# A change to a kernel

A Trainium2 kernel in Tile for eight cores. Each change is traced through the code before it is run; then its result is given, and at the end why.

## The inputs

From the reference program:

~~~python
kernel_name = 'mk_flamingo_gated_d2_seqx_r8_370c61'
~~~

The reference program's inputs, by name, type and shape, before any split over the cores:

~~~text
x: bfloat16 [64, 64, 128]
ctx_1024: bfloat16 [64, 64, 128]
g_xattn: bfloat16 [2]
g_ffn: bfloat16 [2]
L0_xattn_wq_w: bfloat16 [128, 128]
L0_xattn_wq_b: bfloat16 [128]
L0_xattn_wk_w: bfloat16 [128, 128]
L0_xattn_wk_b: bfloat16 [128]
L0_xattn_wv_w: bfloat16 [128, 128]
L0_xattn_wv_b: bfloat16 [128]
L0_xattn_wo_w: bfloat16 [128, 128]
L0_xattn_wo_b: bfloat16 [128]
L0_ffn_Wg: bfloat16 [128, 8]
L0_ffn_W1: bfloat16 [8, 128, 256]
L0_ffn_W2: bfloat16 [8, 128, 256]
L0_ffn_W3: bfloat16 [8, 256, 128]
L1_xattn_w_sim: bfloat16 [384]
L1_xattn_b_sim: bfloat16 [1]
L1_xattn_W_qv: bfloat16 [512, 128]
L1_xattn_b_qv: bfloat16 [128]
L1_ffn_Wg: bfloat16 [8, 128]
L1_ffn_bg: bfloat16 [8]
L1_ffn_W1: bfloat16 [8, 64, 128]
L1_ffn_W2: bfloat16 [8, 128, 64]
~~~

## The kernel

This version passes the check below.

~~~python
import numpy as np
import concourse.tile as tile
from concourse import bass, mybir
BF = mybir.dt.bfloat16
F16 = mybir.dt.float16
F32 = mybir.dt.float32
AF = mybir.ActivationFunctionType
OP = mybir.AluOpType
AX = mybir.AxisListType
PIECES = [(0, 1), (2, 3)]
def input_shard_spec():
    s = (("core_a", "core_b", "hbm"), None, None)
    return {"x": s, "ctx_1024": s}
def _head_masks():
    d = np.arange(128)
    return np.concatenate([np.stack([((d % 32) // 8 == j) for j in range(4)], 1),
                           np.stack([(d // 8 == h) for h in range(16)], 1)], 1).astype(np.float32)
def kernel(tc: tile.TileContext, ins: dict, outs: list) -> None:
    nc = tc.nc
    out = outs[0]
    mask_d = nc.inline_tensor(_head_masks(), name="mask_d")
    with (
        tc.sbuf_pool(name="w", bufs=1) as W,
        tc.sbuf_pool(name="work", bufs=2) as K,
        tc.psum_pool(name="ps", bufs=2) as PS,
    ):
        def wt(shape, dt, name):
            return W.tile(shape, dt, name=name)
        def kt(shape, dt, name, bufs=2):
            return K.tile(shape, dt, name=name, tag=name, bufs=bufs)
        NB = {"S": 3, "t": 2, "m": 2, "y": 1}
        def bank(tag, shape, dt=F32):
            return PS.tile(list(shape), dt, name="ps_" + tag, tag=tag, bufs=NB[tag])
        x_sb = wt([128, 4, 128], BF, "x_sb")
        c_sb = wt([128, 4, 128], BF, "c_sb")
        w4 = [wt([128, 128], BF, "w4_%d" % i) for i in range(4)]
        msk = wt([128, 20], F32, "msk")
        brow = wt([4, 128], BF, "brow")
        rows = wt([11, 128], BF, "rows")
        gts = wt([128, 4], BF, "gts")
        bgb = wt([128, 8], BF, "bgb")
        W1 = wt([128, 8, 256], BF, "W1")
        W2 = wt([128, 8, 256], BF, "W2")
        W3 = wt([128, 8, 2, 128], BF, "W3")
        Wg0 = wt([128, 8], BF, "Wg0")
        Wqv = wt([128, 4, 128], BF, "Wqv")
        V1 = wt([128, 4, 128], BF, "V1")
        V2 = wt([128, 8, 64], BF, "V2")
        bqv = wt([128, 128], BF, "bqv")
        xv = ins["x"][:, :, :].rearrange("b t d -> (b t) d").rearrange("(i p) d -> p i d", p=128)
        cv = ins["ctx_1024"][:, :, :].rearrange("b t d -> (b t) d").rearrange("(i p) d -> p i d", p=128)
        L0 = "L0_xattn_"
        def identity(dt, name):
            t = wt([128, 128], dt, name)
            nc.gpsimd.memset(t[:], 0.0)
            nc.gpsimd.affine_select(out=t[:], in_=t[:], compare_op=OP.not_equal, fill=1.0, base=0,
                                    pattern=[[-1, 128]], channel_multiplier=1)
            return t
        idp = wt([128, 64], F16, "idp")
        warm = wt([128, 512], BF, "warm")
        nc.vector.memset(warm[:], 0.0)
        wact = wt([128, 1], F32, "wact")
        nc.scalar.activation(wact[:], warm[:, 0:1], AF.Exp)
        nc.sync.dma_start(out=x_sb[:], in_=xv)
        nc.scalar.dma_start(out=w4[0][:], in_=ins[L0 + "wk_w"][:, :])
        nc.sync.dma_start(out=c_sb[:], in_=cv)
        nc.scalar.dma_start(out=w4[2][:], in_=ins[L0 + "wq_w"][:, :])
        nc.sync.dma_start(out=msk[:], in_=mask_d[:, :])
        idb = identity(BF, "idb")
        for i, k in enumerate(["wk_b", "wq_b", "wv_b", "wo_b"]):
            (nc.gpsimd if i < 2 else nc.sync).dma_start(out=brow[i:i + 1, :], in_=ins[L0 + k][:].unsqueeze(0))
        idh = identity(F16, "idh")
        mhalf = wt([128, 2], F32, "mhalf")
        nc.gpsimd.memset(mhalf[:], -0.5)
        Vbd = wt([128, 4, 16, 2, 9], BF, "Vbd")
        nc.vector.memset(Vbd[:], 0.0)
        nc.vector.memset(Vbd[0:64, :, :, 0, 8:9], 1.0)
        nc.vector.memset(Vbd[64:128, :, :, 1, 8:9], 1.0)
        onesh = wt([128, 128], F16, "onesh")
        nc.vector.memset(onesh[:], 1.0)
        Bbd = wt([128, 4, 2], F16, "Bbd")
        ATbd = wt([128, 4, 2, 64], F16, "ATbd")
        nc.vector.memset(ATbd[:], 0.0)
        nc.vector.memset(Bbd[:], 0.0)
        nc.scalar.dma_start(out=w4[1][:], in_=ins[L0 + "wv_w"][:, :])
        nc.scalar.dma_start(out=w4[3][:], in_=ins[L0 + "wo_w"][:, :])
        nc.sync.dma_start(out=Wg0[:], in_=ins["L0_ffn_Wg"][:, :])
        nc.sync.dma_start(out=gts[:, 0:2], in_=ins["g_xattn"][:].unsqueeze(0).to_broadcast([128, 2]))
        nc.sync.dma_start(out=gts[:, 2:4], in_=ins["g_ffn"][:].unsqueeze(0).to_broadcast([128, 2]))
        for q in range(2):
            e = slice(4 * q, 4 * q + 4)
            nc.sync.dma_start(out=W1[:, e, :], in_=ins["L0_ffn_W1"][e].rearrange("e c h -> c e h"))
            nc.sync.dma_start(out=W2[:, e, :], in_=ins["L0_ffn_W2"][e].rearrange("e c h -> c e h"))
            nc.sync.dma_start(out=W3[:, e].rearrange("p e k c -> p (e k) c"),
                              in_=ins["L0_ffn_W3"][e].rearrange("e (k p) c -> p (e k) c", p=128))
        nc.sync.dma_start(out=V1[:], in_=ins["L1_ffn_W1"][:, :, :].rearrange("e r d -> (e r) d").rearrange("(k p) d -> p k d", p=128))
        nc.sync.dma_start(out=V2[:], in_=ins["L1_ffn_W2"][:, :, :].rearrange("e d r -> d e r"))
        nc.sync.dma_start(out=rows[0:3, :], in_=ins["L1_xattn_w_sim"][:].rearrange("(a d) -> a d", d=128))
        nc.sync.dma_start(out=rows[3:11, :], in_=ins["L1_ffn_Wg"][:, :])
        nc.sync.dma_start(out=bqv[:], in_=ins["L1_xattn_b_qv"][:].unsqueeze(0).to_broadcast([128, 128]))
        nc.sync.dma_start(out=bgb[:], in_=ins["L1_ffn_bg"][:].unsqueeze(0).to_broadcast([128, 8]))
        nc.sync.dma_start(out=Wqv[:], in_=ins["L1_xattn_W_qv"][:, :].rearrange("(k p) c -> p k c", p=128))
        idf = identity(F32, "idf")
        for b in range(2):
            s = slice(64 * b, 64 * b + 64)
            nc.gpsimd.tensor_copy(idp[s, :], idh[s, s])
        wp = bank("t", (128, 512))
        for i in range(8):
            nc.tensor.matmul(wp[:], warm[:, 0:128], warm[:], start=True, stop=True)
        tg = wt([128, 4], F32, "tg")
        bc = wt([128, 4], F32, "bc")
        bcb = wt([128, 4], BF, "bcb")
        wT = [wt([128, 128], BF, "wT_%d" % i) for i in range(4)]
        def wtrans(i, ev):
            p = bank("t", (128, 128), BF)
            nc.tensor.transpose(p[:], w4[i][:], idb[:])
            ev(wT[i][:], p[:])
        cT = wt([128, 512], BF, "cT")
        KT = wt([128, 512], F16, "KT")
        def prep_k():
            wtrans(0, nc.scalar.copy)
            wtrans(2, nc.scalar.copy)
            p = bank("t", (128, 512), BF)
            for i in range(4):
                nc.tensor.transpose(p[:, i * 128:(i + 1) * 128], c_sb[:, i, :], idb[:])
            nc.scalar.copy(cT[:], p[:])
            p = bank("t", (128, 4), BF)
            nc.tensor.transpose(p[:], brow[:], idb[0:4, 0:4])
            nc.vector.tensor_copy(bc[:], p[:])
            nc.gpsimd.tensor_copy(bcb[:], bc[:])
            p = bank("m", (128, 512))
            nc.tensor.matmul(p[:], wT[0][:], cT[:], start=True, stop=True)
            nc.scalar.activation(KT[:], p[:], AF.Identity, bias=bc[:, 0:1])
        def prep_v():
            wtrans(1, nc.vector.tensor_copy)
            wtrans(3, nc.vector.tensor_copy)
            p = bank("m", (128, 4, 16, 8))
            for i in range(4):
                nc.tensor.matmul(p[:, i].rearrange("p h d -> p (h d)"), cT[:, i * 128:(i + 1) * 128], wT[1][:], start=True, stop=True)
            for b in range(2):
                s = slice(64 * b, 64 * b + 64)
                nc.vector.tensor_copy(Vbd[s, :, :, b, 0:8], p[s])
        xr = wt([128, 4, 128], F32, "xr")
        def prep_xr():
            nc.scalar.activation(tg[:], gts[:], AF.Tanh)
            p = bank("m", (128, 128))
            nc.tensor.matmul(p[:], bcb[:, 2:3].to_broadcast([128, 128]), wT[3][:], start=True, stop=False)
            nc.tensor.matmul(p[:], bcb[:, 3:4].to_broadcast([128, 128]), idb[:], start=False, stop=True)
            t = kt([128, 128], F32, "t_b")
            nc.scalar.activation(t[:], p[:], AF.Copy, scale=tg[:, 0:1])
            for i in range(4):
                nc.gpsimd.tensor_tensor(xr[:, i, :], t[:], x_sb[:, i, :], OP.add)
        def layernorm(src, name, nt):
            st = kt([128, nt, 6], F32, "ln_st")
            mv = kt([128, nt, 2], F32, "ln_mv")
            for i in range(nt):
                nc.vector.bn_stats(st[:, i, :], src[i])
                nc.vector.bn_aggr(mv[:, i, :], st[:, i, :])
            ve = kt([128, nt], F32, "ln_ve")
            nc.vector.tensor_scalar(ve[:], mv[:, :, 1], 1e-5, None, OP.add)
            rs = kt([128, nt], F32, "ln_rs")
            nc.gpsimd.tensor_tensor(rs[:], ve[:], mhalf[:, 0:nt], OP.pow)
            y = kt([128, nt, 128], F16, name)
            for i in range(nt):
                nc.vector.tensor_scalar(y[:, i, :], src[i], mv[:, i, 0:1], rs[:, i:i + 1], OP.subtract, OP.mult)
            return y
        def transposed(y, name, nt, ev):
            p = bank("t", (128, nt * 128), F16)
            for i in range(nt):
                nc.tensor.transpose(p[:, i * 128:(i + 1) * 128], y[:, i, :], idh[:])
            r = kt([128, nt * 128], F16, name)
            ev(r[:], p[:])
            return r, p
        def route(lg, nt):
            t8 = kt([128, nt, 8], F32, "rt_t8")
            for i in range(nt):
                nc.vector.max(t8[:, i, :], lg[:, i, :])
            a = kt([128, nt, 8], F32, "rt_a")
            c = kt([128, nt, 8], F32, "rt_c")
            sh = [128, nt, 8]
            d = kt([128, nt], F32, "rt_d")
            nc.vector.tensor_tensor(d[:], t8[:, :, 0], t8[:, :, 1], OP.add)
            for i in range(nt):
                nc.vector.tensor_scalar(a[:, i, :], lg[:, i, :], t8[:, i, 1:2], 0.5, OP.is_ge, OP.mult)
            nc.vector.scalar_tensor_tensor(c[:], d[:].unsqueeze(2).to_broadcast(sh), -0.5, lg[:], OP.mult, OP.add)
            th = kt([128, nt, 8], F32, "rt_th")
            nc.scalar.activation(th[:], c[:], AF.Tanh)
            C = kt([128, nt, 8], F16, "rt_C")
            nc.vector.scalar_tensor_tensor(C[:], th[:], 1.0, a[:], OP.add, OP.mult)
            return C
        x1 = wt([128, 4, 128], F32, "x1")
        def attn_q(ts):
            nt = len(ts)
            n = nt * 128
            xn = layernorm([x_sb[:, t, :] for t in ts], "xn", nt)
            xT, _ = transposed(xn, "xT", nt, nc.vector.tensor_copy)
            p = bank("m", (128, n))
            nc.tensor.matmul(p[:], wT[2][:], xT[:], start=True, stop=True)
            Q = kt([128, n], F16, "Q")
            nc.scalar.activation(Q[:], p[:], AF.Identity, bias=bc[:, 1:2])
            Qm = kt([128, 4, n], F16, "Qm")
            for j in range(4):
                nc.vector.tensor_scalar(Qm[:, j, :], Q[:], msk[:, j:j + 1], None, OP.mult)
            return Qm
        def attn_s(ts, Qm):
            nt = len(ts)
            Ps = []
            for g in range(4):
                S = bank("S", (128, nt, 256))
                r = slice(32 * g, 32 * g + 32)
                for i, t in enumerate(ts):
                    for b in range(2):
                        nc.tensor.matmul(
                            S[64 * b:64 * b + 64, i, :],
                            KT[r, t * 128 + b * 64:t * 128 + b * 64 + 64],
                            Qm[r, :, i * 128 + b * 64:i * 128 + b * 64 + 64],
                            start=True, stop=True)
                P = kt([128, nt, 256], BF, "P", bufs=8)
                nc.scalar.activation(P[:], S[:], AF.Exp, scale=float(1 / np.sqrt(8.0)))
                Ps.append(P)
            return Ps
        def attn_o(ts, Ps):
            nt = len(ts)
            at = kt([64, 2 * nt, 128], F16, "at")
            for i, t in enumerate(ts):
                O = bank("m", (64, 16, 2, 9))
                for h in range(16):
                    nc.tensor.matmul(O[:, h].rearrange("p b n -> p (b n)"),
                                     Ps[h // 4][:, i, 64 * (h % 4):64 * (h % 4) + 64],
                                     Vbd[:, t, h].rearrange("p b n -> p (b n)"),
                                     start=True, stop=True)
                rs = kt([64, 16, 2], F32, "rs")
                nc.vector.reciprocal(rs[:], O[:, :, :, 8])
                nc.vector.tensor_tensor(
                    at[:, 2 * i:2 * i + 2, :].rearrange("p b (h d) -> p h b d", d=8),
                    O[:, :, :, 0:8], rs[:].unsqueeze(3).to_broadcast([64, 16, 2, 8]), OP.mult)
            p = bank("t", (128, nt * 128), F16)
            for b in range(2 * nt):
                nc.tensor.transpose(p[:, 64 * b:64 * b + 64], at[:, b, :], idh[0:64, 0:64])
            aT = kt([128, nt * 128], F16, "aT")
            nc.scalar.copy(aT[:], p[:])
            p = bank("m", (128, nt, 128))
            for i in range(nt):
                nc.tensor.matmul(p[:, i], aT[:, i * 128:(i + 1) * 128], wT[3][:], start=True, stop=True)
            s = slice(ts[0], ts[0] + nt)
            nc.vector.scalar_tensor_tensor(x1[:, s, :], p[:], tg[:, 0:1], xr[:, s, :], OP.mult, OP.add)
        def ffn0_pre(ts):
            nt = len(ts)
            y = layernorm([x1[:, t, :] for t in ts], "hn", nt)
            hT, _ = transposed(y, "hT", nt, nc.vector.tensor_copy)
            p = bank("m", (128, nt, 8))
            for i in range(nt):
                nc.tensor.matmul(p[:, i], hT[:, i * 128:(i + 1) * 128], Wg0[:], start=True, stop=True)
            lg = kt([128, nt, 8], F32, "lg")
            nc.vector.tensor_copy(lg[:], p[:])
            return y, hT, route(lg, nt)
        x2 = wt([128, 4, 128], F32, "x2")
        def ffn0(ts, hn, hT, C):
            nt = len(ts)
            n = nt * 128
            ne = 4 // nt
            eu = 2 // nt
            ss = []
            for e0 in range(0, 8, eu):
                h = bank("S", (128, eu, 2, n))
                for f in range(eu):
                    for k in range(2):
                        nc.tensor.matmul(h[:, f, k], W1[:, e0 + f, k * 128:(k + 1) * 128], hT[:], start=True, stop=True)
                s = kt([128, eu, 2, n], BF, "s", bufs=16)
                nc.scalar.activation(s[:], h[:], AF.Silu)
                ss.append(s)
            dgc = kt([128, nt, 8, 128], F16, "dgc")
            xc = kt([128, 8, n], F16, "xc")
            for e0 in range(0, 8, ne):
                for i in range(nt):
                    nc.gpsimd.tensor_tensor(dgc[:, i, e0:e0 + ne], idh[:].unsqueeze(1).to_broadcast([128, ne, 128]),
                                            C[:, i, e0:e0 + ne].unsqueeze(2).to_broadcast([128, ne, 128]), OP.mult)
                cb = bank("t", (128, ne, n))
                for i in range(nt):
                    for k in range(ne):
                        nc.tensor.matmul(cb[:, k, i * 128:(i + 1) * 128], hn[:, i, :], dgc[:, i, e0 + k],
                                         start=True, stop=True)
                nc.scalar.copy(xc[:, e0:e0 + ne], cb[:])
            y = bank("y", (128, nt, 128))
            for e0 in range(0, 8, eu):
                g = bank("m", (128, eu, 2, n))
                for f in range(eu):
                    for k in range(2):
                        nc.tensor.matmul(g[:, f, k], W2[:, e0 + f, k * 128:(k + 1) * 128], xc[:, e0 + f, :], start=True, stop=True)
                m = kt([128, eu, 2, n], BF, "mm", bufs=3)
                nc.vector.tensor_tensor(m[:], ss[e0 // eu][:], g[:], OP.mult)
                for f in range(eu):
                    e = e0 + f
                    for i in range(nt):
                        for k in range(2):
                            nc.tensor.matmul(y[:, i], m[:, f, k, i * 128:(i + 1) * 128], W3[:, e, k, :],
                                             start=(e == 0 and i == 0 and k == 0), stop=(e == 7 and k == 1),
                                             skip_group_check=True)
            for i, t in enumerate(ts):
                nc.vector.scalar_tensor_tensor(x2[:, t, :], y[:, i], tg[:, 2:3], x1[:, t, :], OP.mult, OP.add)
        V1T = wt([128, 4, 128], BF, "V1T")
        V2T = wt([128, 4, 128], BF, "V2T")
        rcol = wt([128, 11], F32, "rcol")
        rcolb = wt([128, 11], BF, "rcolb")
        tbq = wt([128, 128], F32, "tbq")
        tg2 = wt([128, 1], F32, "tg2")
        bgf = wt([128, 8], F32, "bgf")
        def late_weights():
            p = bank("t", (128, 4, 128), BF)
            for i in range(4):
                nc.tensor.transpose(p[:, i, :], V1[:, i, :], idb[:])
            nc.scalar.copy(V1T[:], p[:])
            p = bank("t", (128, 4, 128), BF)
            for i in range(4):
                nc.tensor.transpose(p[:, i, :], V2[:, 2 * i:2 * i + 2, :].rearrange("p e r -> p (e r)"), idb[:])
            nc.scalar.copy(V2T[:], p[:])
            p = bank("t", (128, 11), BF)
            nc.tensor.transpose(p[:], rows[:], idb[0:11, 0:11])
            nc.scalar.copy(rcol[:], p[:])
            nc.gpsimd.tensor_copy(rcolb[:], rcol[:])
            nc.gpsimd.tensor_scalar(tbq[:], bqv[:], tg[:, 1:2], 1.0, OP.mult, OP.mult)
            nc.gpsimd.tensor_scalar(tg2[:], tg[:, 3:4], 2.0, 1.0, OP.mult, OP.mult)
            nc.gpsimd.tensor_copy(bgf[:], bgb[:])
        x3 = wt([128, 4, 128], F32, "x3")
        def bidaf(ts):
            nt = len(ts)
            n = nt * 128
            xb = kt([128, nt, 128], F32, "xb")
            for i, t in enumerate(ts):
                nc.gpsimd.tensor_tensor(xb[:, i], x2[:, t, :], tbq[:], OP.add)
            en = layernorm([x2[:, t, :] for t in ts], "en", nt)
            eT, pT = transposed(en, "eT", nt, nc.vector.tensor_copy)
            ew = kt([128, n], F16, "ew")
            nc.scalar.activation(ew[:], pT[:], AF.Identity, scale=rcol[:, 2:3], bias=rcol[:, 1:2])
            S = bank("m", (128, nt, 80))
            for i, t in enumerate(ts):
                for b in range(2):
                    col = i * 128 + b * 64
                    nc.tensor.matmul(S[64 * b:64 * b + 64, i, 0:64], ew[:, col:col + 64],
                                     cT[:, t * 128 + b * 64:t * 128 + b * 64 + 64], start=True, stop=True)
                nc.tensor.matmul(S[:, i, 64:65], eT[:, i * 128:(i + 1) * 128], rcolb[:, 0:1], start=True, stop=True)
            nm = kt([128, nt], F32, "nm")
            nc.vector.tensor_reduce(nm[:], S[:, :, 0:64], AX.X, OP.max, negate=True)
            rm = kt([128, nt], F32, "rm")
            nc.vector.tensor_tensor(rm[:], S[:, :, 64], nm[:], OP.subtract)
            sm = kt([128, nt], F32, "sm")
            ea = kt([128, nt, 64], F16, "ea")
            for i, t in enumerate(ts):
                nc.scalar.activation(ea[:, i], S[:, i, 0:64], AF.Exp, bias=nm[:, i:i + 1], accum_out=sm[:, i:i + 1])
            rc = kt([128, nt], F32, "rc")
            nc.vector.reciprocal(rc[:], sm[:])
            dg = kt([128, nt, 64], F16, "dg")
            p = bank("t", (128, nt, 64))
            for i, t in enumerate(ts):
                nc.vector.tensor_scalar(dg[:, i], idp[:], rc[:, i:i + 1], None, OP.mult)
                for b in range(2):
                    s = slice(64 * b, 64 * b + 64)
                    nc.tensor.matmul(p[s, i], ea[s, i], dg[s, i], start=True, stop=True)
            for b in range(2):
                s = slice(64 * b, 64 * b + 64)
                nc.vector.tensor_copy(ATbd[s, ts[0]:ts[0] + nt, b], p[s])
            p = bank("m", (128, n))
            for i, t in enumerate(ts):
                nc.tensor.matmul(p[:, i * 128:(i + 1) * 128], c_sb[:, t, :], ATbd[:, t].rearrange("p b i -> p (b i)"), start=True, stop=True)
            hq = kt([128, n], F16, "hq")
            nc.scalar.copy(hq[:], p[:])
            F2 = kt([128, n], F16, "F2")
            nc.vector.tensor_tensor(F2[:], eT[:], hq[:], OP.mult)
            p = bank("t", (nt, 2, 64))
            nc.tensor.transpose(p[:].rearrange("p b i -> p (b i)"), rm[:], idf[:])
            m2 = kt([nt, 2], F32, "m2")
            nc.vector.reduce_max(m2[:], p[:], AX.X)
            rb = kt([nt, 2, 64], F32, "rb")
            nc.vector.tensor_tensor(rb[:], p[:], m2[:].unsqueeze(2).to_broadcast([nt, 2, 64]), OP.subtract)
            nc.scalar.activation(rb[:], rb[:], AF.Exp)
            p = bank("t", (128, nt))
            nc.tensor.transpose(p[:], rb[:].rearrange("p b i -> p (b i)"), idf[0:nt, 0:nt])
            for b in range(2):
                s = slice(64 * b, 64 * b + 64)
                nc.vector.tensor_copy(Bbd[s, ts[0]:ts[0] + nt, b], p[s, :])
            p = bank("t", (128, 2, nt, 2))
            for i, t in enumerate(ts):
                nc.tensor.matmul(p[:, 0, i], en[:, i, :], Bbd[:, t, :], start=True, stop=True)
                nc.tensor.matmul(p[:, 1, i], onesh[:], Bbd[:, t, :], start=True, stop=True)
            rsum = kt([128, nt, 2], F32, "rsum")
            nc.vector.reciprocal(rsum[:], p[:, 1])
            hc = kt([128, nt, 2], F16, "hc")
            nc.vector.tensor_tensor(hc[:], p[:, 0], rsum[:], OP.mult)
            F3 = kt([128, n], F16, "F3")
            nc.vector.tensor_tensor(F3[:].rearrange("p (b i) -> p b i", i=64), eT[:].rearrange("p (b i) -> p b i", i=64),
                                    hc[:].rearrange("p i b -> p (i b)").unsqueeze(2).to_broadcast([128, 2 * nt, 64]), OP.mult)
            z = bank("m", (128, nt, 128))
            for i in range(nt):
                for k, f in enumerate([eT, hq, F2, F3]):
                    nc.tensor.matmul(z[:, i], f[:, i * 128:(i + 1) * 128], Wqv[:, k, :], start=(k == 0), stop=(k == 3))
            for i, t in enumerate(ts):
                nc.vector.scalar_tensor_tensor(x3[:, t, :], z[:, i], tg[:, 1:2], xb[:, i], OP.mult, OP.add)
        xo = wt([128, 4, 128], BF, "xo")
        def ffn1(ts):
            nt = len(ts)
            n = nt * 128
            nb = 4 // nt
            y = layernorm([x3[:, t, :] for t in ts], "hn4", nt)
            hT, _ = transposed(y, "hT4", nt, nc.vector.tensor_copy)
            p = bank("m", (128, nt, 8))
            for i in range(nt):
                nc.tensor.matmul(p[:, i], hT[:, i * 128:(i + 1) * 128], rcolb[:, 3:11], start=True, stop=True)
            lg = kt([128, nt, 8], F32, "lg")
            nc.vector.tensor_tensor(lg[:], p[:], bgf[:].unsqueeze(1).to_broadcast([128, nt, 8]), OP.add)
            ge = []
            for q in range(0, 4, nb):
                h = bank("S", (128, nb, n))
                for k in range(nb):
                    nc.tensor.matmul(h[:, k], V1T[:, q + k, :], hT[:], start=True, stop=True)
                g = kt([128, nb, n], BF, "ge", bufs=4)
                nc.scalar.activation(g[:], h[:], AF.Gelu)
                ge.append(g)
            C = route(lg, nt)
            yp = bank("y", (128, nt, 128))
            for q in range(0, 4, nb):
                gb = bank("S", (128, nb, n))
                for k in range(nb):
                    e = 2 * (q + k)
                    for i in range(nt):
                        for f in range(2):
                            nc.tensor.matmul(gb[64 * f:64 * f + 64, k, i * 128:(i + 1) * 128],
                                             C[:, i, e + f:e + f + 1].to_broadcast([128, 64]), idh[:],
                                             start=True, stop=True)
                hg = kt([128, nb, n], BF, "hgm")
                nc.vector.tensor_tensor(hg[:], ge[q // nb][:], gb[:], OP.mult)
                for i in range(nt):
                    for k in range(nb):
                        nc.tensor.matmul(yp[:, i], hg[:, k, i * 128:(i + 1) * 128], V2T[:, q + k, :],
                                         start=(q == 0 and i == 0 and k == 0), stop=(q + k == 3),
                                         skip_group_check=True)
            for i, t in enumerate(ts):
                nc.vector.scalar_tensor_tensor(xo[:, t, :], yp[:, i], tg2[:], x3[:, t, :], OP.mult, OP.add)
        A, B = PIECES
        prep_k()
        qa = attn_q(A)
        pa = attn_s(A, qa)
        qb = attn_q(B)
        prep_v()
        prep_xr()
        attn_o(A, pa)
        pb = attn_s(B, qb)
        fa = ffn0_pre(A)
        attn_o(B, pb)
        late_weights()
        ffn0(A, *fa)
        fb = ffn0_pre(B)
        ffn0(B, *fb)
        bidaf(A)
        ffn1(A)
        bidaf(B)
        every = [wt([128, 8, len(ts) * 128], BF, "every%d" % i) for i, ts in enumerate(PIECES)]
        ov = out[:, :, :].rearrange("b t d -> (b t) d").rearrange("(r i p) d -> p r i d", p=128, i=4)
        with tc.collective(replica_groups=[list(range(8))], shared_outs=[e[:] for e in every], sems=len(PIECES)) as cc:
            for k, ts in enumerate(PIECES):
                if k:
                    ffn1(ts)
                nt = len(ts)
                inc = cc.remote_dma_broadcast_einops(
                    every[k][:], xo[:, ts[0]:ts[0] + nt, :].rearrange("p i d -> p (i d)"),
                    remote_sem=cc.sems[k], repeat="R p f -> S p R f")
                cc.wait_inc(cc.sems[k], inc, acquire=[every[k][:]])
                for i, t in enumerate(ts):
                    nc.sync.dma_start(out=ov[:, :, t], in_=every[k][:, :, i * 128:(i + 1) * 128])
~~~

## The check

Each version is built for the chip and then run in the instruction-level simulator with its race detector on. The run must end, and the outputs must be finite and agree with the reference within bounds. A version can fail by a data race, a semaphore race, a deadlock, NaN or inf, wrong values, a read of memory that it has not written, or a refusal by the build. The simulator fills memory that was never written with NaN and refuses most reads of bytes that still belong to an earlier tile. Tile gives a tile its slot at its first write; tiles of one tag take their slots in the order in which the code first writes them, while other ready work may be reordered; a deadlock over slots is found when the kernel is built.

## Change 1, to the kernel above

~~~diff
--- before.py
+++ after.py
@@ -28,7 +28,7 @@
             return W.tile(shape, dt, name=name)
         def kt(shape, dt, name, bufs=2):
             return K.tile(shape, dt, name=name, tag=name, bufs=bufs)
-        NB = {"S": 3, "t": 2, "m": 2, "y": 1}
+        NB = {"S": 2, "t": 2, "m": 2, "y": 1, "w": 1}
         def bank(tag, shape, dt=F32):
             return PS.tile(list(shape), dt, name="ps_" + tag, tag=tag, bufs=NB[tag])
         x_sb = wt([128, 4, 128], BF, "x_sb")
@@ -56,37 +56,47 @@
             nc.gpsimd.affine_select(out=t[:], in_=t[:], compare_op=OP.not_equal, fill=1.0, base=0,
                                     pattern=[[-1, 128]], channel_multiplier=1)
             return t
+        warm = wt([128, 512], BF, "warm")
         idp = wt([128, 64], F16, "idp")
-        warm = wt([128, 512], BF, "warm")
-        nc.vector.memset(warm[:], 0.0)
+        Vbd = wt([128, 4, 16, 2, 9], BF, "Vbd")
+        Bbd = wt([128, 4, 2], F16, "Bbd")
+        ATbd = wt([128, 4, 2, 64], F16, "ATbd")
+        onesh = wt([128, 128], F16, "onesh")
+        mhalf = wt([128, 2], F32, "mhalf")
         wact = wt([128, 1], F32, "wact")
-        nc.scalar.activation(wact[:], warm[:, 0:1], AF.Exp)
+        tg = wt([128, 4], F32, "tg")
+        bc = wt([128, 4], F32, "bc")
+        bcb = wt([128, 4], BF, "bcb")
+        wT = [wt([128, 128], BF, "wT_%d" % i) for i in range(4)]
+        cT = wt([128, 512], BF, "cT")
+        KT = wt([128, 512], F16, "KT")
+        def fill(dep, k):
+            with tc.high_priority(offset=-100000):
+                p = bank("w", (128, 512))
+                for _ in range(k):
+                    nc.tensor.matmul(p[:], dep, warm[:], start=True, stop=True)
+        msched = tc.manual_schedule()
+        msched.__enter__()
         nc.sync.dma_start(out=x_sb[:], in_=xv)
         nc.scalar.dma_start(out=w4[0][:], in_=ins[L0 + "wk_w"][:, :])
         nc.sync.dma_start(out=c_sb[:], in_=cv)
         nc.scalar.dma_start(out=w4[2][:], in_=ins[L0 + "wq_w"][:, :])
+        for i, k in enumerate(["wk_b", "wq_b", "wv_b", "wo_b"]):
+            nc.sync.dma_start(out=brow[i:i + 1, :], in_=ins[L0 + k][:].unsqueeze(0))
         nc.sync.dma_start(out=msk[:], in_=mask_d[:, :])
+        nc.vector.memset(warm[:], 0.0)
+        nc.scalar.activation(wact[:], warm[:, 0:1], AF.Exp)
         idb = identity(BF, "idb")
-        for i, k in enumerate(["wk_b", "wq_b", "wv_b", "wo_b"]):
-            (nc.gpsimd if i < 2 else nc.sync).dma_start(out=brow[i:i + 1, :], in_=ins[L0 + k][:].unsqueeze(0))
         idh = identity(F16, "idh")
-        mhalf = wt([128, 2], F32, "mhalf")
         nc.gpsimd.memset(mhalf[:], -0.5)
-        Vbd = wt([128, 4, 16, 2, 9], BF, "Vbd")
         nc.vector.memset(Vbd[:], 0.0)
         nc.vector.memset(Vbd[0:64, :, :, 0, 8:9], 1.0)
         nc.vector.memset(Vbd[64:128, :, :, 1, 8:9], 1.0)
-        onesh = wt([128, 128], F16, "onesh")
-        nc.vector.memset(onesh[:], 1.0)
-        Bbd = wt([128, 4, 2], F16, "Bbd")
-        ATbd = wt([128, 4, 2, 64], F16, "ATbd")
-        nc.vector.memset(ATbd[:], 0.0)
-        nc.vector.memset(Bbd[:], 0.0)
         nc.scalar.dma_start(out=w4[1][:], in_=ins[L0 + "wv_w"][:, :])
         nc.scalar.dma_start(out=w4[3][:], in_=ins[L0 + "wo_w"][:, :])
-        nc.sync.dma_start(out=Wg0[:], in_=ins["L0_ffn_Wg"][:, :])
         nc.sync.dma_start(out=gts[:, 0:2], in_=ins["g_xattn"][:].unsqueeze(0).to_broadcast([128, 2]))
         nc.sync.dma_start(out=gts[:, 2:4], in_=ins["g_ffn"][:].unsqueeze(0).to_broadcast([128, 2]))
+        nc.sync.dma_start(out=Wg0[:], in_=ins["L0_ffn_Wg"][:, :])
         for q in range(2):
             e = slice(4 * q, 4 * q + 4)
             nc.sync.dma_start(out=W1[:, e, :], in_=ins["L0_ffn_W1"][e].rearrange("e c h -> c e h"))
@@ -100,37 +110,10 @@
         nc.sync.dma_start(out=bqv[:], in_=ins["L1_xattn_b_qv"][:].unsqueeze(0).to_broadcast([128, 128]))
         nc.sync.dma_start(out=bgb[:], in_=ins["L1_ffn_bg"][:].unsqueeze(0).to_broadcast([128, 8]))
         nc.sync.dma_start(out=Wqv[:], in_=ins["L1_xattn_W_qv"][:, :].rearrange("(k p) c -> p k c", p=128))
-        idf = identity(F32, "idf")
-        for b in range(2):
-            s = slice(64 * b, 64 * b + 64)
-            nc.gpsimd.tensor_copy(idp[s, :], idh[s, s])
-        wp = bank("t", (128, 512))
-        for i in range(8):
-            nc.tensor.matmul(wp[:], warm[:, 0:128], warm[:], start=True, stop=True)
-        tg = wt([128, 4], F32, "tg")
-        bc = wt([128, 4], F32, "bc")
-        bcb = wt([128, 4], BF, "bcb")
-        wT = [wt([128, 128], BF, "wT_%d" % i) for i in range(4)]
         def wtrans(i, ev):
             p = bank("t", (128, 128), BF)
             nc.tensor.transpose(p[:], w4[i][:], idb[:])
             ev(wT[i][:], p[:])
-        cT = wt([128, 512], BF, "cT")
-        KT = wt([128, 512], F16, "KT")
-        def prep_k():
-            wtrans(0, nc.scalar.copy)
-            wtrans(2, nc.scalar.copy)
-            p = bank("t", (128, 512), BF)
-            for i in range(4):
-                nc.tensor.transpose(p[:, i * 128:(i + 1) * 128], c_sb[:, i, :], idb[:])
-            nc.scalar.copy(cT[:], p[:])
-            p = bank("t", (128, 4), BF)
-            nc.tensor.transpose(p[:], brow[:], idb[0:4, 0:4])
-            nc.vector.tensor_copy(bc[:], p[:])
-            nc.gpsimd.tensor_copy(bcb[:], bc[:])
-            p = bank("m", (128, 512))
-            nc.tensor.matmul(p[:], wT[0][:], cT[:], start=True, stop=True)
-            nc.scalar.activation(KT[:], p[:], AF.Identity, bias=bc[:, 0:1])
         def prep_v():
             wtrans(1, nc.vector.tensor_copy)
             wtrans(3, nc.vector.tensor_copy)
@@ -156,10 +139,8 @@
             for i in range(nt):
                 nc.vector.bn_stats(st[:, i, :], src[i])
                 nc.vector.bn_aggr(mv[:, i, :], st[:, i, :])
-            ve = kt([128, nt], F32, "ln_ve")
-            nc.vector.tensor_scalar(ve[:], mv[:, :, 1], 1e-5, None, OP.add)
             rs = kt([128, nt], F32, "ln_rs")
-            nc.gpsimd.tensor_tensor(rs[:], ve[:], mhalf[:, 0:nt], OP.pow)
+            nc.gpsimd.tensor_scalar(rs[:], mv[:, :, 1], 1e-5, -0.5, OP.add, OP.pow)
             y = kt([128, nt, 128], F16, name)
             for i in range(nt):
                 nc.vector.tensor_scalar(y[:, i, :], src[i], mv[:, i, 0:1], rs[:, i:i + 1], OP.subtract, OP.mult)
@@ -189,13 +170,14 @@
             nc.vector.scalar_tensor_tensor(C[:], th[:], 1.0, a[:], OP.add, OP.mult)
             return C
         x1 = wt([128, 4, 128], F32, "x1")
-        def attn_q(ts):
+        def attn_q(ts, xn):
             nt = len(ts)
             n = nt * 128
-            xn = layernorm([x_sb[:, t, :] for t in ts], "xn", nt)
             xT, _ = transposed(xn, "xT", nt, nc.vector.tensor_copy)
+            fill(warm[:, 0:128], 1)
             p = bank("m", (128, n))
             nc.tensor.matmul(p[:], wT[2][:], xT[:], start=True, stop=True)
+            fill(warm[:, 0:128], 1)
             Q = kt([128, n], F16, "Q")
             nc.scalar.activation(Q[:], p[:], AF.Identity, bias=bc[:, 1:2])
             Qm = kt([128, 4, n], F16, "Qm")
@@ -269,18 +251,20 @@
                 s = kt([128, eu, 2, n], BF, "s", bufs=16)
                 nc.scalar.activation(s[:], h[:], AF.Silu)
                 ss.append(s)
-            dgc = kt([128, nt, 8, 128], F16, "dgc")
             xc = kt([128, 8, n], F16, "xc")
             for e0 in range(0, 8, ne):
-                for i in range(nt):
-                    nc.gpsimd.tensor_tensor(dgc[:, i, e0:e0 + ne], idh[:].unsqueeze(1).to_broadcast([128, ne, 128]),
-                                            C[:, i, e0:e0 + ne].unsqueeze(2).to_broadcast([128, ne, 128]), OP.mult)
                 cb = bank("t", (128, ne, n))
-                for i in range(nt):
-                    for k in range(ne):
-                        nc.tensor.matmul(cb[:, k, i * 128:(i + 1) * 128], hn[:, i, :], dgc[:, i, e0 + k],
+                for k in range(ne):
+                    for i in range(nt):
+                        nc.tensor.matmul(cb[:, k, i * 128:(i + 1) * 128],
+                                         C[:, i, e0 + k:e0 + k + 1].to_broadcast([128, 128]), idh[:],
                                          start=True, stop=True)
-                nc.scalar.copy(xc[:, e0:e0 + ne], cb[:])
+                if e0 < 4:
+                    nc.vector.tensor_tensor(xc[:, e0:e0 + ne], cb[:], hT[:].unsqueeze(1).to_broadcast([128, ne, n]), OP.mult)
+                else:
+                    cs = kt([128, ne, n], F16, "cs")
+                    nc.scalar.copy(cs[:], cb[:])
+                    nc.gpsimd.tensor_tensor(xc[:, e0:e0 + ne], cs[:], hT[:].unsqueeze(1).to_broadcast([128, ne, n]), OP.mult)
             y = bank("y", (128, nt, 128))
             for e0 in range(0, 8, eu):
                 g = bank("m", (128, eu, 2, n))
@@ -436,20 +420,44 @@
             for i, t in enumerate(ts):
                 nc.vector.scalar_tensor_tensor(xo[:, t, :], yp[:, i], tg2[:], x3[:, t, :], OP.mult, OP.add)
         A, B = PIECES
-        prep_k()
-        qa = attn_q(A)
+        fill(warm[:, 0:128], 7)
+        xnA = layernorm([x_sb[:, t, :] for t in A], "xn", 2)
+        wtrans(0, nc.scalar.copy)
+        wtrans(2, nc.scalar.copy)
+        p = bank("t", (128, 512), BF)
+        for i in range(4):
+            nc.tensor.transpose(p[:, i * 128:(i + 1) * 128], c_sb[:, i, :], idb[:])
+        nc.scalar.copy(cT[:], p[:])
+        p = bank("t", (128, 4), BF)
+        nc.tensor.transpose(p[:], brow[:], idb[0:4, 0:4])
+        nc.vector.tensor_copy(bc[:], p[:])
+        p = bank("m", (128, 512))
+        nc.tensor.matmul(p[:], wT[0][:], cT[:], start=True, stop=True)
+        fill(warm[:, 0:128], 1)
+        nc.scalar.activation(KT[:], p[:], AF.Identity, bias=bc[:, 0:1])
+        qa = attn_q(A, xnA)
+        xnB = layernorm([x_sb[:, t, :] for t in B], "xn", 2)
+        qb = attn_q(B, xnB)
+        idf = identity(F32, "idf")
+        for b in range(2):
+            s = slice(64 * b, 64 * b + 64)
+            nc.gpsimd.tensor_copy(idp[s, :], idh[s, s])
+        nc.gpsimd.memset(onesh[:], 1.0)
+        nc.gpsimd.memset(Bbd[:], 0.0)
+        nc.gpsimd.memset(ATbd[:], 0.0)
+        nc.gpsimd.tensor_copy(bcb[:], bc[:])
+        msched.__exit__(None, None, None)
         pa = attn_s(A, qa)
-        qb = attn_q(B)
         prep_v()
         prep_xr()
         attn_o(A, pa)
         pb = attn_s(B, qb)
+        attn_o(B, pb)
         fa = ffn0_pre(A)
-        attn_o(B, pb)
+        fb = ffn0_pre(B)
+        ffn0(A, *fa)
+        ffn0(B, *fb)
         late_weights()
-        ffn0(A, *fa)
-        fb = ffn0_pre(B)
-        ffn0(B, *fb)
         bidaf(A)
         ffn1(A)
         bidaf(B)
~~~

### Trace

1. The diff in order.
- `NB`: "S" falls from 3 to 2 and a tag "w" with one buffer is added.
- Prologue: tile() calls move up; `fill` is new; `tc.manual_schedule()` is entered before the loads; all four `brow` loads go to sync; the memsets of `onesh`, `Bbd` and `ATbd` leave VectorE.
- `wp` and `prep_k` go; the body of `prep_k` is written inline at the end.
- `layernorm`: `ln_ve` goes; one GpSimd `tensor_scalar` makes `rs`.
- `attn_q` takes `xn` and gains two fills.
- `ffn0`: `dgc` goes; `cb` is built from a broadcast of `C`; `xc` comes from VectorE or, through the new tag "cs", from GpSimd.
- Tail: manual section, `fill` calls, `idf`/`idp`/memsets moved, and a new order of `attn_o`, `ffn0_pre`, `ffn0`, `late_weights`.

2. PSUM space. S 2 + t 2 + m 2 + y 1 + w 1 = 8 banks. The PSUM page of the Trainium skill gives 8 banks of 2 KiB per partition. The fill tile is (128, 512) fp32, 2048 bytes, exactly one bank. `cb` with ne = 2 and n = 256 is 512 fp32, also one bank. It fits with none spare.

3. Does S with 2 buffers lock? `attn_s(A)` writes four S tiles; tile 2 needs the Exp that reads tile 0. That Exp needs only a P slot: pa takes 4 of 8, pb the other 4. In `ffn0`, eight S tiles per piece are freed by Silu into tag "s", 16 buffers, 8 + 8 in all. In `ffn1`, nb = 2, so two `h` tiles, freed by Gelu into "ge" (4 buffers), then two `gb` tiles freed by the multiply into "hgm". Each `gb` is read before `yp` needs it. No S tile waits on a later S tile.

4. Fill. `p = bank("w", (128, 512))` is written by k matmuls from `warm`, 7 at first and 1 afterwards. `nc.vector.memset(warm[:], 0.0)` comes earlier in the section, so `warm` is written. Nothing reads `p`; the next fill takes the same slot after the previous matmuls, and they are on the same engine. Every matmul has start=True, stop=True on zeros. No other tile uses tag "w", so even a fill pushed late by `offset=-100000` holds no slot others need. How that priority combines with the manual section is not printed.

5. Can the manual section, taken in code order, block itself? TensorE: 7 fills, two `wtrans`, four transposes of `c_sb`, the `brow` transpose, the K matmul, a fill, then xT, Q with fills, twice. VectorE: memsets, layernorm A, `bc`, xT and Qm for A, layernorm B, xT and Qm for B. GpSimd: idb, idh, mhalf, rs A, rs B, idf, idp, memsets, bcb. ScalarE: two loads, wact, two loads, wT0, wT2, cT, KT, Q A, Q B.
Each consumer is written after its producer, in one code order over all engines. Tag t: wtrans(0) slot 0, wtrans(2) slot 1, the `c_sb` tile back to slot 0 after the copy to `wT[0]`, the `brow` tile to slot 1 after `wT[2]`. xT of A can take slot 0 after `nc.scalar.copy(cT[:], p[:])`. Tag m: K, Q A, then Q B on K's slot, after the KT activation. All of these precede in the text, so there is no cycle.

6. Names. `prep_k` has no remaining caller. `p`, `i`, `b` and `s` at kernel level are rebound locally inside each helper that uses them. `idf` is assigned after `bidaf` is defined but before it is called. `attn_q(ts, xn)` receives `xnA` and `xnB`; tag "xn" has 2 buffers. `tg`, `bc`, `bcb`, `wT`, `cT` and `KT` are now created earlier, under the same names.

7. First reads of moved buffers. `bcb` is read in `prep_xr`; `nc.gpsimd.tensor_copy(bcb[:], bc[:])` precedes it. `idp`, `onesh`, `Bbd`, `ATbd` and `idf` are first used in `bidaf`, after the section. The `Bbd` and `ATbd` blocks `[s, ..., b]` overwrite the diagonal only, and the zeros elsewhere come from the GpSimd memsets written earlier. `Vbd` is still zeroed and given its ones before `prep_v`. `mhalf` is written and no longer read, which is harmless. `brow` rows 0 to 3 are all loaded before the transpose.

8. Layernorm. `nc.gpsimd.tensor_scalar(rs[:], mv[:, :, 1], 1e-5, -0.5, OP.add, OP.pow)` reads SBUF `mv`, shape [128, 2] with step 2, and writes [128, 2]. GpSimd touches no PSUM here. (var + 1e-5)^-0.5 is the former value. The old code ran pow on this engine as `tensor_tensor`; whether the immediate form takes pow the Trainium skill does not say, so this stays a small open risk. `rs` is per partition, so each Q7 core reads its own partitions.

9. `ffn0`. For each k and i the stationary operand is `C[:, i, e0+k]` broadcast to 128 columns and the moving one is `idh`, both F16. A matmul is lhsT.T @ rhs, so out[m, t] = sum over p of C[p]·I[p, t] = C[t] on every row m. Multiplying by `hT` at [feature, token] gives hT·C, the same as hn.T @ diag(C). Columns i·128 match the layout of `hT`.
Trips: e0 = 0, 2 go to VectorE with one PSUM input, `cb`, and one SBUF input; e0 = 4, 6 copy to `cs`, then GpSimd reads `cs` and `hT`, both SBUF. Copying C to F16 is exact, since it was F16. xc[:, 0:8] is fully written. Do several start=True matmuls in one bank harm one another? Each is a complete product on its own columns, and `first_mm` clears bits, not data (PSUM page), so earlier columns survive. A zero column step lies inside the TensorE page's fast-load range of -1,023 to 1,024.

10. New order and tag lifetimes. `fa` and `fb` are now both live before `ffn0(A)`: "hT" 2, "rt_C" 2, "hn" 2 buffers, so two tiles each fit. The third `rt_C` is in `ffn1(A)`, after `ffn0(A)` has read the first. Tag y has one buffer: `ffn0(B)` waits for the x2 reads of A, which need only `tg` and `x1`. g tiles (tag m) for B are written after those of A; "mm" with 3 buffers drains into y. `ffn0_pre(B)` reads x1 of B, now after `attn_o(B)`. `late_weights` still precedes `bidaf(A)`, its first reader, and `tg` comes from `prep_xr`.

11. SBUF: `dgc` took 2 × 4096 bytes; `cs` takes 2 × 1024. The total falls. The collective code is unchanged and still reads `xo` after `ffn1`.

12. Weighing. No read before a write, no slot cycle and no changed arithmetic was found. The riskiest new access is the `cb` broadcast product, closed by `hT[:].unsqueeze(1).to_broadcast([128, ne, n])` on matching token columns. What remains open is the unseen manual section with the priority offset, and pow as an immediate on GpSimd. The expectation is that this version will pass.

Verdict before the run: it passes the check (chance of passing: 83 in 100).

### Result

The version was refused by the build.

~~~text
AssertionError: tensor_scalar on nc.gpsimd: op0=add and op1=pow must each be one of bypass, add, subtract, mult, max, min, is_equal, is_gt, is_ge, is_le, is_lt, the Pool engine's TENSOR_SCALAR op set (neuron-cc: NCC_IXCG966 "Instruction engine check failed (Pool)"; a bit-vector op pair is a Vector-engine-only form there, NCC_IBIR766). not_equal and the bit-vector ops run on nc.vector.tensor_scalar; divide, pow, mod and abs_max on neither engine's tensor_scalar
~~~

## Trying a fix

The message refuses a `tensor_scalar` on `nc.gpsimd` with op0=add and op1=pow: `pow` is outside the op set it lists for the Pool engine. The only such line is the one the change put into `layernorm`, `nc.gpsimd.tensor_scalar(rs[:], mv[:, :, 1], 1e-5, -0.5, OP.add, OP.pow)`. Step 8 left this form open, but did not predict the refusal. VectorE's `tensor_scalar` is no way out, since the message excludes `pow` there too. The repair needs a permitted addition and the power as the `tensor_tensor` that the passing kernel built. The message allows `add` and `mult` on this engine, so the addition can stay on GpSimd and VectorE still loses it. `mhalf` is still filled. The other GpSimd `tensor_scalar` lines, for `tbq` and `tg2`, use only `mult`.

~~~diff
--- before.py
+++ after.py
@@ -141,5 +141,7 @@
                 nc.vector.bn_aggr(mv[:, i, :], st[:, i, :])
             rs = kt([128, nt], F32, "ln_rs")
-            nc.gpsimd.tensor_scalar(rs[:], mv[:, :, 1], 1e-5, -0.5, OP.add, OP.pow)
+            ve = kt([128, nt], F32, "ln_ve")
+            nc.gpsimd.tensor_scalar(ve[:], mv[:, :, 1], 1e-5, 1.0, OP.add, OP.mult)
+            nc.gpsimd.tensor_tensor(rs[:], ve[:], mhalf[:, 0:nt], OP.pow)
             y = kt([128, nt, 128], F16, name)
             for i in range(nt):
~~~

Both ops of the new `tensor_scalar` are on the printed list, multiplying by 1.0 changes nothing, and the power has the form that passed before. `mhalf` is set on GpSimd before the first layernorm in the manual section. `ve` adds two buffers of 8 bytes per partition, far below what `dgc` released. The same partitions are written and read. The remaining risk is a later fault hidden by the refusal, chiefly in the manual section or the prioritised fills. Chance of passing: 80 in 100.

The patched version passed the check.

The run confirms that the build takes `add` with `mult` on GpSimd followed by `pow` as a `tensor_tensor`, and that the rest of change 1 passes in the simulator; the patched version was not run on a chip. The patch cures the fault and keeps the addition off VectorE. It gives up the folding into one instruction and reads `mhalf` again. The addition could also stand on VectorE, as in the passing kernel.

## Why change 1 failed

The builder checks both ops of a GpSimd `tensor_scalar` against a fixed list, and `OP.pow` in the `layernorm` line is not on it; the first call that reaches the line is the one that makes `xnA`. The rule comes from the message alone. Before the change the two ops stood in separate instructions: the epsilon was added on VectorE, and the power was a GpSimd `tensor_tensor` with a tensor of -0.5 as its second operand, so no `tensor_scalar` carried a power. The build's refusal leaves no program.

The trace in hindsight. Step 8 went wrong. It quoted the deciding line, checked its memory, shape and arithmetic, and then left the operator as "a small open risk"; step 12 named it as open again and still forecast a pass. That pow had run on GpSimd as `tensor_tensor` does not show that `tensor_scalar` accepts it there. Step 12 also ranked the `cb` broadcast product as the riskiest new access, above the line that was refused.

The printed code held a hint: the passing `layernorm` used a tile `mhalf` holding nothing but -0.5, so that pow could take a tensor operand, and spent a separate VectorE add before it, although a two-op `tensor_scalar` with immediates was in use elsewhere on GpSimd with `OP.mult, OP.mult`. Step 7 saw that `mhalf` was no longer read and rightly called that harmless in itself, but did not ask why the tile had been needed. The patched version passed with the manual section and the priority offset in place, so the other risk that step 12 left open did not fail the check.

To carry over. When a change gives a `tensor_scalar` a new op or a new engine, or folds another instruction into one, check each of its ops against the set that this instruction takes on that engine; another instruction's use of the op there proves nothing. A constant tile that the change leaves unread is a reason to ask why it was there.
